# Transformer layer: softmax attention, then top-two routed expert feed-forward, post-norm

A Trainium2 kernel in raw Bass, and a series of changes to it. Each change is traced through the code, then its result is given.

The kernel first runs attention chunk by chunk (four tiles of 128 tokens): the tensor engine forms scores and value products, ScalarE takes exponentials and copies, DVE does maxima and statistics, and Pool raises variances to the power -0.5. The normalised rows are kept in `x1_all` and scattered by Pool to per-expert regions of `routed`. An expert phase then walks groups of four row tiles loaded by SP, applies two products with a normalisation and GELU between them, and scatters results to `chosen`. A final phase adds each token's two expert rows to `x1_all`, normalises again and stores. Every engine runs its own program, and counted semaphores order all of them; on DVE, `Chain` counts steps on `dve_chain` so that `sync()` can wait for earlier DVE results.

## The inputs

The reference program's inputs, by name, type and shape:

~~~text
L0_attn_x: float32 [8, 1024, 128]
L0_attn_w_q: float32 [128, 128]
L0_attn_b_q: float32 [128]
L0_attn_w_k: float32 [128, 128]
L0_attn_b_k: float32 [128]
L0_attn_w_v: float32 [128, 128]
L0_attn_b_v: float32 [128]
L0_attn_w_out: float32 [128, 128]
L0_attn_b_out: float32 [128]
L0_ffn_Wr: float32 [128, 16]
L0_ffn_br: float32 [16]
L0_ffn_W1: float32 [16, 128, 128]
L0_ffn_b1: float32 [16, 128]
L0_ffn_g1: float32 [16, 128]
L0_ffn_be1: float32 [16, 128]
L0_ffn_W2: float32 [16, 128, 128]
L0_ffn_b2: float32 [16, 128]
~~~

## The kernel

This version passes the check below. Parts that the changes do not touch are left out, as marked.

~~~python
from contextlib import ExitStack
import concourse.bass as bass
from concourse import mybir
F32 = mybir.dt.float32
F32R = mybir.dt.float32r
BF16 = mybir.dt.bfloat16
I32 = mybir.dt.int32
U32 = mybir.dt.uint32
ALU = mybir.AluOpType
ACT = mybir.ActivationFunctionType
AX = mybir.AxisListType
P = 128
EPS = 1e-5
def wait(engine, sem, value):
    if isinstance(value, int) and value <= 0:
        return
    engine.wait_ge(sem, value)
class Chain:
    def __init__(self, engine, sem):
        self.engine, self.sem, self.base, self.steps = engine, sem, 0, 0
    def then(self, instruction):
        instruction.then_inc(self.sem, 1)
        self.steps += 1
    def sync(self, behind=0):
        wait(self.engine, self.sem, self.base + self.steps - behind)
    def enter(self, per_iteration, i):
        self.outer, self.per = self.base + self.steps, per_iteration
        self.base, self.steps = self.outer + i * per_iteration, 0
    def leave(self, iterations):
        assert self.steps == self.per, self.steps
        self.base, self.steps = self.outer + iterations * self.per, 0
class Group:
    def __init__(self, number, fours, quarter):
        self.number, self.fours, self.quarter = number, fours, quarter
        self.parity, self.pairs = quarter % 2, 2 * fours + quarter // 2
    def ahead(self, d):
        q = self.quarter + d
        return Group(self.number + d, self.fours + q // 4, q % 4)
    def within(self, groups):
        return not isinstance(self.number, int) or 0 <= self.number < groups
# ... lines 41 to 53 left out
def post_ln_moe_layer(nc, x, w_q, b_q, w_k, b_k, w_v, b_v, w_out, b_out,
                      w_r, b_r, w_1, b_1, g_1, be_1, w_2, b_2, out):
    NB, S, D = x.shape
    E = w_r.shape[1]
    H = w_1.shape[2]
    N = NB * S
    TILES = S // P
    CHUNK = 4
    CHUNKS = NB * TILES // CHUNK
    CW = CHUNK * P
    KT = S // P
    assert D == P and H == P and TILES == 2 * CHUNK and NB % 2 == 0
    SCALE = float(D) ** -0.5
    REGION = N + P
    ROW = D + 4
    EXPERT_TILES = -(-(2 * N // P + E) // CHUNK) * CHUNK
    GROUPS = EXPERT_TILES // CHUNK
    assert GROUPS % 4 == 0 and GROUPS >= 12 and EXPERT_TILES <= 2 * P
    with ExitStack() as ctx, ExitStack() as late:
        def sb(name, shape, dt=F32, stack=None):
            return (stack or ctx).enter_context(nc.sbuf_tensor(name, shape, dt))
        def sem(name):
            return ctx.enter_context(nc.semaphore(name))
        routed = nc.dram_tensor("routed_rows", [E * REGION, ROW], F32).ap()
        chosen = nc.dram_tensor("expert_rows", [2 * N, D], F32).ap()
        x_v = x.rearrange("n (p j) d -> n p j d", p=P)
        out_v = out.rearrange("n (p c j) d -> n c p j d", p=P, c=2)
        chosen_v = chosen.rearrange("(n p c j k) d -> n c p j k d", n=NB, p=P, c=2, k=2)
        ident = sb("ident", [P, P])
        partition = sb("partition", [P, 1])
# ... lines 84 to 89 left out
        ones = sb("ones", [P, P])
        x1_all = sb("x1_all", [P, CHUNKS, CHUNK, D])
        g_rows = sb("g_rows", [E, 2, H])
        g_cols = sb("g_cols", [P, 2, E])
        minus_half = sb("minus_half", [P, CHUNK])
# ... lines 95 to 99 left out
        var = sb("var", [P, 2, CHUNK])
        minus_mean = sb("minus_mean", [P, 2, CHUNK])
        shift = sb("shift", [P, 2, CHUNK])
        rstd = sb("rstd", [P, 2, CHUNK])
        stats = sb("stats", [P, 2, CHUNK, 6])
        mean_var = sb("mean_var", [P, 2, CHUNK, 2])
# ... lines 106 to 112 left out
        with ExitStack() as early:
            def sb1(name, shape, dt=F32):
                return sb(name, shape, dt, early)
# ... lines 116 to 130 left out
            row_ids = sb1("row_ids", [P, 2, CHUNK])
            x_tok = [sb1(f"x_tok{i}", [P, TILES, D]) for i in range(2)]
            xT = sb1("xT", [P, S])
            qkT_hi = [[sb1(f"{n}T_hi{i}", [P, S], F32R) for n in "qk"] for i in range(2)]
# ... lines 135 to 143 left out
            summed = sb1("summed", [P, CHUNK, D])
            x1 = [sb1(f"x1_{i}", [P, CHUNK, ROW]) for i in range(2)]
            x1T = sb1("x1T", [P, CW])
            logits = sb1("logits", [P, CHUNK, E])
# ... lines 148 to 160 left out
        def sb2(name, shape, dt=F32):
            return sb(name, shape, dt, late)
# ... lines 163 to 176 left out
        scores = [ctx.enter_context(nc.psum_tensor(f"scores{i}", [P, 2, 512], F32)) for i in range(2)]
        turned = ctx.enter_context(nc.psum_tensor("turned", [P, 2, 512], F32))
        value_sum = ctx.enter_context(nc.psum_tensor("value_sum", [P, 512], F32))
        work = ctx.enter_context(nc.psum_tensor("work", [P, 512], F32))
        (weights_in, consts_in, expert_in, gains_in, iota_done, ident_ready, setup_pe, setup_dve,
         proj_filled, proj_split, proj_taken, scores_ready, max_ready, probs_ready, turned_ready,
         pT_ready, values_ready, attnT_copied, attn_ready, attn_taken,
         var_ready, rstd_ready, x1_ready, x1_turned, x1T_ready, logits_ready, logits_taken,
         mask_ready, exp_ready, rank_ready, rank_taken, place_ready, pad_ready, pad_in,
         table_pe, table_ready, pool_const, cols_ready) = [sem(n) for n in (
             "weights_in consts_in expert_in gains_in iota_done ident_ready setup_pe setup_dve "
             "proj_filled proj_split proj_taken scores_ready max_ready probs_ready turned_ready "
             "pT_ready values_ready attnT_copied attn_ready attn_taken "
             "var_ready rstd_ready x1_ready x1_turned x1T_ready logits_ready logits_taken "
             "mask_ready exp_ready rank_ready rank_taken place_ready pad_ready pad_in "
             "table_pe table_ready pool_const cols_ready").split()]
        x_in = [sem(f"x_in{i}") for i in range(2)]
        res_in = [sem(f"res_in{i}") for i in range(2)]
        scattered = [sem(f"scattered{i}") for i in range(2)]
        x1_kept = sem("x1_kept")
        rows_in = [sem(f"rows_in{i}") for i in range(4)]
        (in_turned, inT_ready, hidden_ready, ev_ready, er_ready, normed_ready, norm_turned,
# ... lines 199 to 203 left out
        pair_in = [sem(f"pair_in{i}") for i in range(2)]
        pair_mixed, fv_ready, fr_ready, shift_ready, final_ready = [
            sem(n) for n in "pair_mixed fv_ready fr_ready shift_ready final_ready".split()]
        final_out = [sem(f"final_out{i}") for i in range(2)]
        dve_chain, dve_held, pool_held = sem("dve_chain"), sem("dve_held"), sem("pool_held")
        BATCH_LOOPS = (NB - 4) // 2
        def projection_bank(n, j):
            if isinstance(n, int) and n == 0:
                return (turned[:, 0, :], turned[:, 1, :], scores[0][:, 0, :], scores[0][:, 1, :],
                        scores[1][:, 0, :], scores[1][:, 1, :])[j % 6]
            return work
        def live(chunk):
            return not isinstance(chunk, int) or chunk >= 0
        block = ctx.enter_context(nc.Block())
        def expert_registers(engine, name, groups):
            return [engine.alloc_register(f"{name}{i}") for i in range(CHUNK * groups)]
        def load_experts(engine, registers, group):
            n = len(registers)
            engine.load(registers, tile_table[0:1, bass.ds(group * CHUNK, n)])
            return [engine.snap(r, min_val=0, max_val=E - 1) for r in registers]
        @block.sync
        def _(sp):
            for i, w in enumerate((w_q, w_k, w_v, w_out)):
                sp.dma_start(w_rows[i][:], w).then_inc(weights_in, 16)
            sp.dma_start(x_tok[0][:], x_v[0]).then_inc(x_in[0], 16)
            for dst, b in ((bq, b_q), (bk, b_k), (bv, b_v)):
                sp.dma_start(dst[:], b.rearrange("(d a) -> d a", a=1)).then_inc(consts_in, 16)
            sp.dma_start(bout_bc[:], b_out.rearrange("(a d) -> a d", a=1).to_broadcast([P, D])).then_inc(consts_in, 16)
            sp.dma_start(wr_sb[:], w_r).then_inc(consts_in, 16)
            sp.dma_start(br_bc[:], b_r.rearrange("(a d) -> a d", a=1).to_broadcast([P, E])).then_inc(consts_in, 16)
            sp.dma_start(g_rows[:, 0, :], g_1).then_inc(gains_in, 16)
            sp.dma_start(g_rows[:, 1, :], be_1).then_inc(gains_in, 16)
            sp.dma_start(x_tok[1][:], x_v[1]).then_inc(x_in[1], 16)
            sp.dma_start(w1_sb[:], w_1.rearrange("e i h -> i e h")).then_inc(expert_in, 16)
            sp.dma_start(w2_sb[:], w_2.rearrange("e i h -> i e h")).then_inc(expert_in, 16)
            sp.dma_start(b1_bc[:], b_1.rearrange("(a e) h -> a e h", a=1).to_broadcast([P, E, H])).then_inc(expert_in, 16)
            sp.dma_start(b2_row[:], b_2.rearrange("(a e) h -> a e h", a=1)).then_inc(expert_in, 16)
            def batch(n, p, load=True):
                for c in range(2):
                    wait(sp, attn_taken, 2 * n + c - 1)
                    sp.dma_start(x_res[c][:], x_v[n][:, CHUNK * c:CHUNK * (c + 1), :]).then_inc(res_in[c], 16)
                if load:
                    wait(sp, proj_filled, 8 * n + 2)
                    sp.dma_start(x_tok[p][:], x_v[n + 2]).then_inc(x_in[p], 16)
            batch(0, 0)
            with sp.Fori(0, BATCH_LOOPS) as i:
                batch(2 * i + 1, 1)
                batch(2 * i + 2, 0)
            batch(NB - 3, 1)
            batch(NB - 2, 0, load=False)
            batch(NB - 1, 1, load=False)
            ends = [sp.alloc_register(f"end{i}") for i in range(4)]
            sp.wait_ge(pad_ready, 1)
            for e0 in range(0, E, 4):
                sp.load(ends, base_i[0:1, e0:e0 + 4])
                for i, r in enumerate(ends):
                    e = e0 + i
                    start = sp.snap(r, min_val=e * REGION, max_val=e * REGION + N)
                    sp.dma_start(routed[bass.ds(start, P), :], pad_row[:]).then_inc(pad_in, 16)
            sp.wait_ge(table_ready, 1)
            sp.wait_ge(pad_in, 16 * E)
            for c in range(2):
                sp.wait_ge(scattered[c], 16 * 2 * CHUNK * (CHUNKS // 2))
            row_registers = [sp.alloc_register(f"row{i}") for i in range(CHUNK)]
            def rows(g):
                if not g.within(GROUPS):
                    return
                sp.load(row_registers, tile_table[0:1, bass.ds(g.number * CHUNK + 2 * P, CHUNK)])
                wait(sp, in_turned, g.number - 3)
                wait(sp, ev_ready, g.number - 3)
                for t, r in enumerate(row_registers):
                    row = sp.snap(r, min_val=0, max_val=E * REGION - P)
                    sp.dma_start(row_in[g.quarter][:, t, :],
                                 routed[bass.ds(row, P), :]).then_inc(rows_in[g.quarter], 16)
            walk_groups(sp, GROUPS, rows, 0, 0)
            for p in range(2):
                sp.wait_ge(delivered[p], 16 * CHUNK * (GROUPS // 2))
            def pair_rows(n, c):
                wait(sp, pair_mixed, 2 * n + c - 1)
                sp.dma_start(pair[c][:], chosen_v[n][c]).then_inc(pair_in[c], 16)
            def store(n, c):
                sp.wait_ge(final_ready, 2 * n + c + 1)
                sp.dma_start(out_v[n][c], final[c][:]).then_inc(final_out[c], 16)
# ... lines 287 to 289 left out
            pair_rows(1, 1)
            with sp.Fori(0, NB - 2) as n:
                for c in range(2):
                    store(n, c)
                    pair_rows(n + 2, c)
            for n in range(NB - 2, NB):
                for c in range(2):
                    store(n, c)
            for c in range(2):
                sp.wait_ge(final_out[c], 16 * NB)
        @block.gpsimd
        def _(pool):
            def hold():
                pool.sem_inc(pool_held, 1)
            pool.iota(iota_i[:, 0:P], [[1, P]], base=0, channel_multiplier=0).then_inc(iota_done, 1)
            pool.iota(iota_i[:, P:P + 1], [[1, 1]], base=0, channel_multiplier=1).then_inc(iota_done, 1)
            pool.memset(minus_half[:], -0.5).then_inc(pool_const, 1)
            pool.memset(ones_h[:], 1.0).then_inc(pool_const, 1)
            pool.memset(pad_row[:], 0.0).then_inc(pool_const, 1)
            pool.memset(x1[0][:], 0.0).then_inc(pool_const, 1)
            pool.memset(x1[1][:], 0.0).then_inc(pool_const, 1)
            pool.wait_ge(pool_const, 5)
            def scale(C):
                pool.wait_ge(var_ready, C + 1)
                pool.tensor_tensor(rstd[:, 0, :], var[:, 0, :], minus_half[:], ALU.pow).then_inc(rstd_ready, 1)
                pool.wait_ge(rstd_ready, 2 * C + 1)
                pool.tensor_tensor(shift[:, 0, :], minus_mean[:, 0, :], rstd[:, 0, :], ALU.mult).then_inc(rstd_ready, 1)
            def keep(C, c):
                pool.wait_ge(x1_ready, C + 1)
                pool.tensor_copy(x1_all[:, bass.ds(C, 1), :, :].rearrange("p a t d -> p (a t) d"),
                                 x1[c][:, :, 0:D]).then_inc(x1_kept, 1)
            def scatter(C, c):
                pool.wait_ge(place_ready, C + 1)
                hold()
                for t in range(CHUNK):
                    for s in range(2):
                        pool.indirect_dma_start(
                            routed, bass.IndirectOffsetOnAxis(ap=place[c][:, s, t:t + 1], axis=0),
                            x1[c][:, t, :], None).then_inc(scattered[c], 16)
            scale(0)
            keep(0, 0)
            with pool.Fori(0, CHUNKS // 2 - 1) as i:
                for c in range(2):
                    scale(2 * i + c + 1)
                    keep(2 * i + c + 1, 1 - c)
                    scatter(2 * i + c, c)
            scale(CHUNKS - 1)
            keep(CHUNKS - 1, 1)
            scatter(CHUNKS - 2, 0)
            scatter(CHUNKS - 1, 1)
            def expert_step(g):
                if g.within(GROUPS):
                    pool.wait_ge(ev_ready, g.number + 1)
                    wait(pool, normed_ready, g.number - 1)
                    pool.tensor_tensor(rstd[:, g.parity, :], var[:, g.parity, :], minus_half[:],
                                       ALU.pow).then_inc(er_ready, 1)
                g = g.ahead(-2)
                if g.within(GROUPS):
                    pool.wait_ge(result_taken, g.number + 1)
                    hold()
                    for t in range(CHUNK):
                        pool.indirect_dma_start(
                            chosen, bass.IndirectOffsetOnAxis(ap=dest[g.quarter][:, t:t + 1], axis=0),
                            row_out[g.parity][:, t, :], None, bounds_check=2 * N - 1,
                            oob_is_err=False).then_inc(delivered[g.parity], 16)
            walk_groups(pool, GROUPS, expert_step, 0, 2)
            def mix(k, n, c):
                pool.wait_ge(pair_in[c], 16 * (n + 1))
                wait(pool, fv_ready, k - 1)
                pool.tensor_tensor(mixed[c][:], pair[c][:, :, 0, :], pair[c][:, :, 1, :],
                                   ALU.add).then_inc(pair_mixed, 1)
            def final_scale(k, c):
                pool.wait_ge(fv_ready, k + 1)
                wait(pool, final_ready, k - 1)
                pool.tensor_tensor(rstd[:, c, :], var[:, c, :], minus_half[:], ALU.pow).then_inc(fr_ready, 1)
            for k in range(4):
                mix(k, k // 2, k % 2)
                if k >= 2:
                    final_scale(k - 2, k % 2)
            with pool.Fori(0, NB - 2) as i:
                for c in range(2):
                    mix(2 * i + 4 + c, i + 2, c)
                    final_scale(2 * i + 2 + c, c)
            for c in range(2):
                final_scale(2 * NB - 2 + c, c)
        @block.tensor
        def _(pe):
            pe.wait_ge(weights_in, 64)
            pe.wait_ge(ident_ready, 1)
            for i, src in enumerate((0, 1, 3)):
                mm = pe.transpose(work[:, i * P:(i + 1) * P], w_rows[src][:], ident[:])
            mm.then_inc(setup_pe, 1)
            def values_setup():
                pe.wait_ge(setup_dve, 2)
                pe.matmul(value_sum[:, 0:D], w_rows[2][:], woutT[:], start=True, stop=True)
                pe.matmul(value_sum[:, D:2 * D], bv_cols[:], woutT[:], start=True, stop=True)
                pe.wait_ge(gains_in, 32)
                for i in range(2):
                    mm = pe.transpose(value_sum[:, 2 * D + i * E:2 * D + (i + 1) * E], g_rows[:, i, :],
                                      ident[0:E, 0:E])
                mm.then_inc(setup_pe, 1)
                pe.wait_ge(setup_dve, 5)
            def three_passes(dst, a_hi, a_lo, b_hi, b_lo, start=True, stop=True):
                pe.matmul(dst, a_hi, b_hi, start=start, stop=False)
                pe.matmul(dst, a_hi, b_lo, start=False, stop=False)
                return pe.matmul(dst, a_lo, b_hi, start=False, stop=stop)
            def project(n, m, p, j):
# ... lines 397 to 399 left out
                if j < 2:
                    pe.wait_ge(x_in[p], 16 * (m + 1))
                    for t in range(CHUNK):
                        mm = pe.transpose(bank[:, t * P:(t + 1) * P], x_tok[p][:, h * CHUNK + t, :], ident[:])
                elif j < 6:
                    k = (j - 2) // 2
# ... lines 406 to 414 left out
            def score(s, p, j):
                wait(pe, probs_ready, s - 1)
                q = slice(j * P, (j + 1) * P)
                for h in range(2):
                    k = slice(h * CW, (h + 1) * CW)
                    mm = three_passes(scores[j % 2][:, h, :], qkT_hi[p][0][:, q], qkT_lo[p][0][:, q],
                                      qkT_hi[p][1][:, k], qkT_lo[p][1][:, k])
                mm.then_inc(scores_ready, 1)
# ... lines 423 to 431 left out
            def weigh(C, c, vp, r):
                if r == 0:
                    pe.wait_ge(pT_ready, 8 * (C + 1))
                    wait(pe, attnT_copied, C)
                for k in (2 * r, 2 * r + 1):
                    mm = pe.matmul(value_sum[:], v[vp][:, k, :], pT[c][:, k, :], start=(k == 0), stop=(k == KT - 1))
                if r == 3:
                    mm.then_inc(values_ready, 1)
            def turn_back(C):
                pe.wait_ge(attnT_copied, C + 1)
                for t in range(CHUNK):
                    mm = pe.transpose(work[:, t * P:(t + 1) * P], attnT[:, t * P:(t + 1) * P], ident[:])
                mm.then_inc(attn_ready, 1)
            def turn_x1(C, c):
                pe.wait_ge(x1_ready, C + 1)
                for t in range(CHUNK):
                    mm = pe.transpose(work[:, t * P:(t + 1) * P], x1[c][:, t, 0:D], ident[:])
                mm.then_inc(x1_turned, 1)
            def router(C):
                pe.wait_ge(x1T_ready, C + 1)
                for t in range(CHUNK):
                    mm = pe.matmul(work[:, t * E:(t + 1) * E], x1T[:, t * P:(t + 1) * P], wr_sb[:],
                                   start=True, stop=True)
                mm.then_inc(logits_ready, 1)
# ... lines 456 to 517 left out
            with pe.Fori(0, BATCH_LOOPS) as i:
                batch(2 * i + 2, i + 1, 0)
                batch(2 * i + 3, i + 1, 1)
            batch(NB - 2, NB // 2 - 1, 0)
            batch(NB - 1, NB // 2 - 1, 1, score_next=False, project_next=False)
            for C in (CHUNKS, CHUNKS + 1):
                for r in range(4):
                    if C == CHUNKS:
                        weigh(C - 1, 1, 1, r)
                    work_free(C, r)
                    route(C, C % 2, r)
            work_free(CHUNKS + 2, 0)
            rank_picks(CHUNKS - 1)
            pe.wait_ge(cols_ready, 2)
            for i in range(4):
                mm = pe.matmul(work[0:1, i * P:(i + 1) * P], tile_cols[:, i:i + 1], ident[:], start=True, stop=True)
            mm.then_inc(table_pe, 1)
            pe.wait_ge(cols_ready, 4)
            for i in range(2):
                mm = pe.matmul(value_sum[:, i * P:(i + 1) * P], expert_cols[:, i, :], ident[:], start=True, stop=True)
            mm.then_inc(table_pe, 1)
            pe.wait_ge(table_ready, 1)
            pe.wait_ge(expert_in, 64)
            registers = expert_registers(pe, "expert", 3)
            def turn_rows(g):
                pe.wait_ge(rows_in[g.quarter], 16 * CHUNK * (g.fours + 1))
                wait(pe, inT_ready, g.number - 1)
                for t in range(CHUNK):
                    mm = pe.transpose(scores[g.parity][:, 0, t * P:(t + 1) * P], row_in[g.quarter][:, t, 0:D], ident[:])
                mm.then_inc(in_turned, 1)
            def first_product(g, experts):
                p = g.parity
                pe.wait_ge(inT_ready, g.number + 1)
                wait(pe, ev_ready, g.number - 1)
                for t in range(CHUNK):
                    mm = pe.matmul(scores[p][:, 1, t * H:(t + 1) * H], inT[p][:, t * P:(t + 1) * P],
                                   w1_sb[:, bass.ds(experts[t], 1), :], start=True, stop=True)
                mm.then_inc(hidden_ready, 1)
            def turn_hidden(g):
                p = g.parity
                pe.wait_ge(normed_ready, g.number + 1)
                for t in range(CHUNK):
                    mm = pe.transpose(turned[:, p, t * P:(t + 1) * P], normed[p][:, t, :], ident[:])
                mm.then_inc(norm_turned, 1)
            def second_bias(g, experts):
                wait(pe, result_taken, g.number - 1)
                dst = (value_sum, work)[g.parity]
                for t in range(CHUNK):
                    pe.matmul(dst[:, t * D:(t + 1) * D], ones[0:1, :], b2_row[0:1, bass.ds(experts[t], 1), :],
                              start=(t == 0), stop=False)
            def second_product(g, experts):
                pe.wait_ge(actT_ready, g.number + 1)
                dst = (value_sum, work)[g.parity]
                for t in range(CHUNK):
                    mm = pe.matmul(dst[:, t * D:(t + 1) * D], actT[g.parity][:, t * P:(t + 1) * P],
                                   w2_sb[:, bass.ds(experts[t], 1), :], start=False, stop=(t == CHUNK - 1))
                mm.then_inc(result_ready, 1)
            def expert_step(g):
                last, after = g.ahead(-1), g.ahead(1)
                if isinstance(g.number, int):
                    start = min(max(last.number, 0), GROUPS - 3)
                    skip = last.number - start
                else:
                    start, skip = last.number, 0
                experts = load_experts(pe, registers, start)
                if last.within(GROUPS):
                    experts_last = experts[CHUNK * skip:]
                if after.within(GROUPS):
                    experts_after = experts[CHUNK * (skip + 2):]
                if last.within(GROUPS):
                    turn_hidden(last)
                    second_bias(last, experts_last)
                if after.within(GROUPS):
                    first_product(after, experts_after)
                if g.ahead(2).within(GROUPS):
                    turn_rows(g.ahead(2))
                if last.within(GROUPS):
                    second_product(last, experts_last)
            walk_groups(pe, GROUPS, expert_step, 2, 1)
        @block.scalar
        def _(act):
# ... lines 599 to 612 left out
            def exponent(s, j, zp):
                act.wait_ge(max_ready, s + 1)
                wait(act, turned_ready, 2 * (s - 1))
                act.activation(probs[j % 2][:], scores[j % 2][:].rearrange("p a b -> p (a b)"), ACT.Exp,
                               bias=minus_max[:, j % 2:j % 2 + 1],
                               accum_out=total[:, zp * TILES + j:zp * TILES + j + 1]).then_inc(probs_ready, 1)
            def take_turned(s, C, c, r):
                if r == 0:
                    wait(act, values_ready, C - 1)
                for h in range(2):
                    act.wait_ge(turned_ready, 2 * s + h + 1)
                    act.copy(pT[c][:, 4 * h:4 * h + 4, r * P:(r + 1) * P],
                             turned[:, h, :].rearrange("p (k q) -> p k q", k=4)).then_inc(pT_ready, 1)
            def copy_values(C):
                act.wait_ge(values_ready, C + 1)
                wait(act, attn_ready, C)
                act.copy(attnT[:], value_sum[:]).then_inc(attnT_copied, 1)
            def normalise(C, c, k):
                act.wait_ge(rstd_ready, 2 * C + 2)
                wait(act, scattered[c], 16 * 2 * CHUNK * k)
                for t in range(CHUNK):
                    a = act.activation(x1[c][:, t, 0:D], summed[:, t, :], ACT.Identity,
                                       bias=shift[:, 0, t:t + 1], scale=rstd[:, 0, t:t + 1])
                a.then_inc(x1_ready, 1)
            def route(C, c, r, k):
                if r == 1 and live(C - 3):
# ... lines 639 to 642 left out
                if r == 2 and live(C - 2):
                    act.wait_ge(x1_turned, C - 1)
                    wait(act, logits_ready, C - 2)
                    act.copy(x1T[:], work[:]).then_inc(x1T_ready, 1)
                if r == 3 and live(C - 1) and (not isinstance(C, int) or C <= CHUNKS):
                    copy_values(C - 1)
            def batch(n, p, score_next=True, project_next=True):
# ... lines 650 to 665 left out
            with act.Fori(0, BATCH_LOOPS) as i:
                batch(2 * i + 2, 0)
                batch(2 * i + 3, 1)
            batch(NB - 2, 0)
            batch(NB - 1, 1, score_next=False, project_next=False)
            for C in (CHUNKS, CHUNKS + 1):
                for r in range(4):
                    route(C, C % 2, r, NB - 1)
            route(CHUNKS + 2, 0, 1, None)
            act.preload_act_table(ACT.Gelu)
            act.wait_ge(table_ready, 1)
            registers = expert_registers(act, "expert", 1)
            def take_rows(g):
                act.wait_ge(in_turned, g.number + 1)
                wait(act, hidden_ready, g.number - 1)
                act.copy(inT[g.parity][:], scores[g.parity][:, 0, :]).then_inc(inT_ready, 1)
            def gelu(g, experts):
                p = g.parity
                act.wait_ge(norm_turned, g.number + 1)
                for t in range(CHUNK):
                    a = act.activation(actT[p][:, t * P:(t + 1) * P], turned[:, p, t * P:(t + 1) * P], ACT.Gelu,
                                       bias=g_cols[:, 1, bass.ds(experts[t], 1)],
                                       scale=g_cols[:, 0, bass.ds(experts[t], 1)])
                a.then_inc(actT_ready, 1)
# ... lines 690 to 700 left out
            def expert_step(g):
                if g.ahead(-2).within(GROUPS):
                    weigh_results(g.ahead(-2))
                last = g.ahead(-1)
                if last.within(GROUPS):
                    gelu(last, load_experts(act, registers, last.number))
                if g.ahead(2).within(GROUPS):
                    take_rows(g.ahead(2))
            walk_groups(act, GROUPS, expert_step, 2, 2)
            def final_rows(k, n, c):
                act.wait_ge(shift_ready, k + 1)
                wait(act, final_out[c], 16 * n)
                for t in range(CHUNK):
                    a = act.activation(final[c][:, t, :], x1_all[:, bass.ds(k, 1), t, :].rearrange("p a d -> p (a d)"),
                                       ACT.Identity, bias=shift[:, c, t:t + 1], scale=rstd[:, c, t:t + 1])
                a.then_inc(final_ready, 1)
# ... lines 717 to 722 left out
        def _(dve):
            chain = Chain(dve, dve_chain)
            then, sync = chain.then, chain.sync
            def hold():
                dve.sem_inc(dve_held, 1)
            dve.wait_ge(iota_done, 2)
# ... lines 729 to 749 left out
            then(dve.tensor_scalar(bq[:], bq[:], SCALE, None, ALU.mult))
            dve.tensor_scalar(bv_cols[:], ones[:], bv[:, 0:1], None, ALU.mult).then_inc(setup_dve, 1)
            sync()
            def take_values_setup():
                dve.wait_ge(setup_pe, 2)
                dve.tensor_copy(wvo[:], value_sum[:, 0:D]).then_inc(setup_dve, 1)
                dve.tensor_tensor(bvo_bc[:], value_sum[:, D:2 * D], bout_bc[:], ALU.add).then_inc(setup_dve, 1)
                dve.tensor_copy(g_cols[:], value_sum[:, 2 * D:2 * D + 2 * E].rearrange("p (a e) -> p a e", a=2))\
                    .then_inc(setup_dve, 1)
                dve.wait_ge(setup_dve, 5)
# ... lines 760 to 775 left out
            def maximum(s, j):
                dve.wait_ge(scores_ready, s + 1)
                dve.tensor_reduce(minus_max[:, j % 2:j % 2 + 1], scores[j % 2][:], AX.XY, ALU.max,
                                  negate=True).then_inc(max_ready, 1)
# ... lines 780 to 829 left out
            def take_ranks(C, c):
                dve.wait_ge(rank_ready, C + 1)
                then(dve.tensor_tensor(base[:, 1 - c, :], base[:, c, :], work[:, CHUNK * E:(CHUNK + 1) * E], ALU.add))
                dve.tensor_tensor(rank[:], work[:, 0:CHUNK * E].rearrange("p (t e) -> p t e", t=CHUNK),
                                  base[:, c:c + 1, :].to_broadcast([P, CHUNK, E]), ALU.add).then_inc(rank_taken, 1)
            def place_rows(C, c):
# ... lines 836 to 838 left out
                for s in range(2):
                    then(dve.tensor_tensor(rank_k[:, s], picked[:, s], rank[:], ALU.mult))
                sync(behind=2)
                then(dve.reciprocal(gate_sum[:, 1, :], gate_sum[:, 0, :]))
                then(dve.tensor_copy(x1[c][:, :, D:D + 1], row_ids[:, c, :].rearrange("p (t a) -> p t a", a=1)))
                then(dve.tensor_copy(x1[c][:, :, D + 1:D + 2], top_f[:, :, 1:2]))
                sync(behind=2)
                then(dve.tensor_tensor(gate_p[:], expd[:, :, E:E + 2],
                                       gate_sum[:, 1, :].rearrange("p (t a) -> p t a", a=1).to_broadcast([P, CHUNK, 2]),
                                       ALU.mult))
                then(dve.tensor_reduce(place_f[:], rank_k[:], AX.X, ALU.add))
                sync(behind=1)
# ... lines 851 to 858 left out
                sync()
                dve.tensor_tensor(x1[c][:, :, D + 2:D + 4], gate_p[:],
                                  gate_sum[:, 3, :].rearrange("p (t a) -> p t a", a=1).to_broadcast([P, CHUNK, 2]),
                                  ALU.mult).then_inc(place_ready, 1)
            def route_before(C, c, r, zp, k):
                if r == 0 and live(C - 3):
                    pick_experts(C - 3, 1 - c)
                if r == 1 and live(C - 2):
                    attention_rows(C - 2, c, zp, k)
                if r == 2 and live(C - 3):
                    take_ranks(C - 3, 1 - c)
            def route_after(C, c, r):
                if r == 2 and live(C - 3):
                    place_rows(C - 3, 1 - c)
# ... lines 873 to 898 left out
            chain.leave(BATCH_LOOPS)
            batch(NB - 2, 0)
            batch(NB - 1, 1, score_next=False, project_next=False)
            for C in (CHUNKS, CHUNKS + 1):
                for r in range(4):
                    route_before(C, C % 2, r, 1, NB - 1)
                    route_after(C, C % 2, r)
            pick_experts(CHUNKS - 1, 1)
            take_ranks(CHUNKS - 1, 1)
            place_rows(CHUNKS - 1, 1)
            sync()
            end = base[:, 0, :]
# ... lines 911 to 938 left out
            then(dve.tensor_tensor(per_tile2[:], per_tile[:],
                                   tiles.rearrange("p (a e) -> p a e", a=1).to_broadcast([P, 2, E]), ALU.mult))
            then(dve.tensor_reduce(tile_cols[:, 0:2], per_tile[:], AX.X, ALU.add))
            sync()
# ... lines 943 to 946 left out
            sync()
            then(dve.tensor_scalar(tab[:, 7, 0:2], tab[:, 7, 0:2], float(P), None, ALU.mult))
            sync()
            then(dve.scalar_tensor_tensor(out=tab[:, 6, 0:2], in0=tile_cols[:, 0:2], scalar=float(REGION),
                                          in1=tab[:, 7, 0:2], op0=ALU.mult, op1=ALU.add))
            sync()
            dve.tensor_scalar(tile_cols[:, 2:4], tab[:, 6, 0:2], base[:, 0, E - 1:E], None,
                              ALU.min).then_inc(cols_ready, 1)
            dve.tensor_scalar(tile_cols[:, 0:2], tile_cols[:, 0:2], float(E - 1), None,
                              ALU.min).then_inc(cols_ready, 1)
            dve.wait_ge(cols_ready, 2)
            for i in range(2):
                dve.tensor_scalar(expert_cols[:, i, :], ones[:], tile_cols[:, i:i + 1], None,
                                  ALU.mult).then_inc(cols_ready, 1)
            dve.wait_ge(table_pe, 1)
            dve.tensor_copy(tile_table[:], work[0:1, :]).then_inc(table_ready, 1)
            dve.wait_ge(table_pe, 2)
            then(dve.tensor_copy(expert_of_tile[:], value_sum[:, 0:2 * P]))
            dve.wait_ge(table_ready, 1)
            dve.wait_ge(expert_in, 64)
            sync()
            registers = expert_registers(dve, "expert", 1)
            def hidden_rows(g, experts):
                p, q = g.parity, g.quarter
                dve.wait_ge(hidden_ready, g.number + 1)
                wait(dve, normed_ready, g.number - 1)
                for t in range(CHUNK):
                    then(dve.tensor_tensor(hidden[p][:, t, :], scores[p][:, 1, t * H:(t + 1) * H],
                                           b1_bc[:, bass.ds(experts[t], 1), :].rearrange("p a h -> p (a h)"), ALU.add))
                column_of = lambda i: row_in[q][:, :, D + i]
                then(dve.tensor_tensor(is_second[:], column_of(1),
                                       expert_of_tile[:, bass.ds(g.number * CHUNK, CHUNK)], ALU.is_equal))
                sync(behind=1)
                for t in range(CHUNK):
                    then(dve.bn_stats(stats[:, p, t, :], hidden[p][:, t, :]))
                sync(behind=CHUNK)
                then(dve.tensor_tensor(dest_f[:], is_second[:], column_of(0), ALU.add))
                then(dve.tensor_tensor(gate_part[:, 0, :], is_second[:], column_of(3), ALU.mult))
                then(dve.tensor_tensor(gate_part[:, 1, :], is_second[:], column_of(2), ALU.mult))
                sync(behind=3)
                hold()
                for t in range(CHUNK):
                    then(dve.bn_aggr(mean_var[:, p, t, :], stats[:, p, t, :]))
                sync(behind=CHUNK)
                if not isinstance(g.number, int) or g.number >= 4:
                    dve.wait_ge(delivered[p], 16 * CHUNK * (g.pairs - 1))
                then(dve.tensor_copy(dest[q][:], dest_f[:]))
                then(dve.tensor_tensor(gate_part[:, 2, :], column_of(2), gate_part[:, 1, :], ALU.subtract))
                sync(behind=2)
                dve.tensor_scalar(var[:, p, :], mean_var[:, p, :, 1], EPS, None, ALU.add).then_inc(ev_ready, 1)
                sync()
                dve.tensor_tensor(gate[q][:], gate_part[:, 0, :], gate_part[:, 2, :], ALU.add).then_inc(gate_ready, 1)
            def norm_rows(g):
                p = g.parity
                dve.wait_ge(er_ready, g.number + 1)
                wait(dve, norm_turned, g.number - 1)
                for t in range(CHUNK):
                    a = dve.tensor_scalar(normed[p][:, t, :], hidden[p][:, t, :], mean_var[:, p, t, 0:1],
                                          rstd[:, p, t:t + 1], ALU.subtract, ALU.mult)
                a.then_inc(normed_ready, 1)
            def expert_step(g):
                if g.within(GROUPS):
                    experts = load_experts(dve, registers, g.number)
                if g.ahead(-1).within(GROUPS):
                    norm_rows(g.ahead(-1))
                if g.within(GROUPS):
                    hidden_rows(g, experts)
            per_step = 3 * CHUNK + 6
            walk_groups(dve, GROUPS, expert_step, 0, 1,
                        enter=lambda i: chain.enter(4 * per_step, i), leave=chain.leave)
            def final_rows(k):
                return x1_all[:, bass.ds(k, 1), :, :].rearrange("p a t d -> p (a t) d")
            def final_statistics(k, c):
                dve.wait_ge(pair_mixed, k + 1)
                then(dve.tensor_tensor(final_rows(k), mixed[c][:], final_rows(k), ALU.add))
                sync()
                hold()
                rows = final_rows(k)
                for t in range(CHUNK):
                    then(dve.bn_stats(stats[:, c, t, :], rows[:, t, :]))
                sync()
                hold()
                for t in range(CHUNK):
                    then(dve.bn_aggr(mean_var[:, c, t, :], stats[:, c, t, :]))
                wait(dve, fr_ready, k - 1)
                sync()
                dve.tensor_scalar(var[:, c, :], mean_var[:, c, :, 1], EPS, None, ALU.add).then_inc(fv_ready, 1)
                wait(dve, shift_ready, k - 1)
                then(dve.tensor_scalar(minus_mean[:, c, :], mean_var[:, c, :, 0], -1.0, None, ALU.mult))
            def final_shift(k, c):
                dve.wait_ge(fr_ready, k + 1)
                wait(dve, final_ready, k - 1)
                sync(behind=0)
                dve.tensor_tensor(shift[:, c, :], minus_mean[:, c, :], rstd[:, c, :], ALU.mult).then_inc(shift_ready, 1)
            for k in range(4):
                if k >= 2:
                    final_shift(k - 2, k % 2)
                final_statistics(k, k % 2)
            with dve.Fori(0, NB - 2) as i:
                chain.enter(2 * (2 * CHUNK + 2), i)
                for c in range(2):
                    final_shift(2 * i + 2 + c, c)
                    final_statistics(2 * i + 4 + c, c)
            chain.leave(NB - 2)
            for c in range(2):
                final_shift(2 * NB - 2 + c, c)
_INS = ["L0_attn_x", "L0_attn_w_q", "L0_attn_b_q", "L0_attn_w_k", "L0_attn_b_k", "L0_attn_w_v", "L0_attn_b_v",
        "L0_attn_w_out", "L0_attn_b_out", "L0_ffn_Wr", "L0_ffn_br", "L0_ffn_W1", "L0_ffn_b1", "L0_ffn_g1",
        "L0_ffn_be1", "L0_ffn_W2", "L0_ffn_b2"]
def kernel(**inputs):
# ... lines 1057 to 1062 left out
    for name in _INS:
        a = _np.ascontiguousarray(inputs[name])
        arrays[f"in_{name}_dram"] = a
        args.append(nc.dram_tensor(f"in_{name}_dram", a.shape, _mybir.dt.from_np(a.dtype), kind="ExternalInput").ap())
    shape = inputs["L0_attn_x"].shape
    out = nc.dram_tensor("out_0_dram", shape, _mybir.dt.float32, kind="ExternalOutput").ap()
# ... lines 1069 to 1072 left out
~~~

## The check

Each version is built for the chip and then run in the instruction-level simulator with its race detector on. The run must end, and the outputs must be finite and agree with the reference within bounds. A version can fail by a data race (a PSUM bank conflict among them), a semaphore race, a deadlock, NaN or inf, wrong values, a read of memory that it has not written, or a refusal by the build. The simulator fills memory that was never written with NaN and refuses most reads of bytes that still belong to an earlier tile.

## Change 1, to the kernel above

~~~diff
--- before.py
+++ after.py
@@ -963,7 +963,6 @@
             dve.wait_ge(table_pe, 2)
             then(dve.tensor_copy(expert_of_tile[:], value_sum[:, 0:2 * P]))
             dve.wait_ge(table_ready, 1)
-            dve.wait_ge(expert_in, 64)
             sync()
             registers = expert_registers(dve, "expert", 1)
             def hidden_rows(g, experts):
@@ -1020,7 +1019,6 @@
                 dve.wait_ge(pair_mixed, k + 1)
                 then(dve.tensor_tensor(final_rows(k), mixed[c][:], final_rows(k), ALU.add))
                 sync()
-                hold()
                 rows = final_rows(k)
                 for t in range(CHUNK):
                     then(dve.bn_stats(stats[:, c, t, :], rows[:, t, :]))
~~~

The change removes DVE's wait for `expert_in` to reach 64 before the expert groups, and the `hold()` between the add and the `bn_stats` calls in `final_statistics`. Two things are to be checked: whether DVE's reads of `b1_bc` in `hidden_rows` remain ordered behind the loads that increment `expert_in`, and whether the `bn_stats` reads of `x1_all` remain ordered behind the add that writes those rows.

`b1_bc` is the third of four loads that each raise `expert_in` by 16, so 64 means that all four have landed. DVE reads it in `hidden_rows`, behind `dve.wait_ge(hidden_ready, g.number + 1)`. In the printed code `hidden_ready` is raised only by the last matmul of `first_product`, and the tensor engine passes `pe.wait_ge(expert_in, 64)` before its first expert group. A `hidden_ready` of 1 thus already stands behind 64 on `expert_in`, so every read of `b1_bc` is ordered, and an engine still waits for those increments.

In `final_statistics` the add is issued through `then`, so it raises `dve_chain` and counts as a step. The `sync()` that stays waits for all steps, the add included, before the first `bn_stats`. The Trainium skill's VectorE page names such a semaphore as one cure for a stale same-engine read after write. The deleted `hold()` only raises `dve_held`, on which no printed line waits. It is no chain step either: a call still adds 1 + 4 + 4 + 1 = 10, matching `2 * CHUNK + 2`. The rows are written before they are read.

Verdict: it passes the check.

Result: the version passed the check.

## Change 2, to the kernel above

~~~diff
--- before.py
+++ after.py
@@ -537,7 +537,6 @@
                 mm = pe.matmul(value_sum[:, i * P:(i + 1) * P], expert_cols[:, i, :], ident[:], start=True, stop=True)
             mm.then_inc(table_pe, 1)
             pe.wait_ge(table_ready, 1)
-            pe.wait_ge(expert_in, 64)
             registers = expert_registers(pe, "expert", 3)
             def turn_rows(g):
                 pe.wait_ge(rows_in[g.quarter], 16 * CHUNK * (g.fours + 1))
~~~

The change removes the tensor engine's wait for `expert_in` to reach 64 before the expert groups, leaving DVE's own wait in place. Two things are to be checked: whether the reads of `b2_row` and `w2_sb` in `second_bias` and `second_product` are ordered behind their loads, and whether the reads of `w1_sb` by the earliest `first_product` calls are ordered behind its load.

`turn_hidden(last)` waits for `normed_ready` at `g.number + 1`, and `second_bias` and `second_product` of that group follow it in the tensor engine's program. `normed_ready` is raised by DVE's `norm_rows`, which comes after `dve.wait_ge(expert_in, 64)`. Four loads of 16 make 64, so `b2_row` and `w2_sb` have landed before either is read.

`first_product` for groups 0 and 1 has no path through that DVE wait: `wait(pe, ev_ready, g.number - 1)` asks for -1 and 0. It does wait for `inT_ready`, which follows `in_turned`, which follows `turn_rows` and its wait for `rows_in` at 64, four row loads of 16. The next loads on that semaphore need `in_turned` at 1 (at 2 for group 1), so this 64 is a full count.

SP issues the `w1_sb` load earlier than the row loads, and each spans 128 partitions, hence 16 DMA engines. The Trainium skill's DMA page states that an engine's semaphore write lands after every earlier write of that engine, so `w1_sb` is in place. DVE's wait keeps an engine behind the `expert_in` increments.

Verdict: it passes the check.

Result: the version passed the check.

## Change 3, on top of change 1

~~~diff
--- before.py
+++ after.py
@@ -537,7 +537,6 @@
                 mm = pe.matmul(value_sum[:, i * P:(i + 1) * P], expert_cols[:, i, :], ident[:], start=True, stop=True)
             mm.then_inc(table_pe, 1)
             pe.wait_ge(table_ready, 1)
-            pe.wait_ge(expert_in, 64)
             registers = expert_registers(pe, "expert", 3)
             def turn_rows(g):
                 pe.wait_ge(rows_in[g.quarter], 16 * CHUNK * (g.fours + 1))
~~~

The change removes the tensor engine's wait for `expert_in` to reach 64, in a version where DVE no longer has that wait. Two things are to be checked: whether the reads of `w1_sb` in `first_product` are ordered behind its load by some remaining wait, and whether DVE's reads of `b1_bc` in `hidden_rows` are ordered behind the load of `b1_bc`.

`first_product` waits for `inT_ready`, which follows `in_turned` and so `turn_rows`, which waits for `rows_in` at 64, the full count of four row loads. SP issues those after the `w1_sb` load, and both use 128 partitions, hence 16 DMA engines. By the Trainium skill's DMA page an engine's semaphore write lands after all its earlier writes, so `w1_sb` is in place when it is read.

`b1_bc` is loaded by SP before the row loads too. DVE reads it after `hidden_ready`, which the same `first_product` raises, so that data is also ordered.

The semaphore itself decides. Four loads raise `expert_in` by 16 each, to 64. In the version it starts from, DVE no longer waits on it, and `pe.wait_ge(expert_in, 64)` was the only printed wait left. With that line deleted, none remains; SP's closing waits are on `final_out`. The program ends with `expert_in` raised to 64 and no engine waiting on it, which is a semaphore race. By that page's rule the data traced above is still ordered; the rule broken is the check's.

Verdict: it fails with a semaphore race.

Result: the version failed with a semaphore race.

~~~text
SemaphoreRace: The program ends on core 0 but no engine of the core is ordered after these semaphore increments. Wait for each on core 0 before the program ends (a plain Pool drain also waits for Pool's own DMAs):
  semaphore $102 expert_in: SP (I-69) (incremented it to 64)
~~~

## Change 4, to the kernel above

~~~diff
--- before.py
+++ after.py
@@ -312,12 +312,6 @@
             def scale(C):
                 pool.wait_ge(var_ready, C + 1)
                 pool.tensor_tensor(rstd[:, 0, :], var[:, 0, :], minus_half[:], ALU.pow).then_inc(rstd_ready, 1)
-                pool.wait_ge(rstd_ready, 2 * C + 1)
-                pool.tensor_tensor(shift[:, 0, :], minus_mean[:, 0, :], rstd[:, 0, :], ALU.mult).then_inc(rstd_ready, 1)
-            def keep(C, c):
-                pool.wait_ge(x1_ready, C + 1)
-                pool.tensor_copy(x1_all[:, bass.ds(C, 1), :, :].rearrange("p a t d -> p (a t) d"),
-                                 x1[c][:, :, 0:D]).then_inc(x1_kept, 1)
             def scatter(C, c):
                 pool.wait_ge(place_ready, C + 1)
                 hold()
@@ -327,14 +321,11 @@
                             routed, bass.IndirectOffsetOnAxis(ap=place[c][:, s, t:t + 1], axis=0),
                             x1[c][:, t, :], None).then_inc(scattered[c], 16)
             scale(0)
-            keep(0, 0)
             with pool.Fori(0, CHUNKS // 2 - 1) as i:
                 for c in range(2):
                     scale(2 * i + c + 1)
-                    keep(2 * i + c + 1, 1 - c)
                     scatter(2 * i + c, c)
             scale(CHUNKS - 1)
-            keep(CHUNKS - 1, 1)
             scatter(CHUNKS - 2, 0)
             scatter(CHUNKS - 1, 1)
             def expert_step(g):
@@ -358,20 +349,25 @@
                 wait(pool, fv_ready, k - 1)
                 pool.tensor_tensor(mixed[c][:], pair[c][:, :, 0, :], pair[c][:, :, 1, :],
                                    ALU.add).then_inc(pair_mixed, 1)
-            def final_scale(k, c):
+            def scale(k, c):
                 pool.wait_ge(fv_ready, k + 1)
                 wait(pool, final_ready, k - 1)
                 pool.tensor_tensor(rstd[:, c, :], var[:, c, :], minus_half[:], ALU.pow).then_inc(fr_ready, 1)
-            for k in range(4):
-                mix(k, k // 2, k % 2)
-                if k >= 2:
-                    final_scale(k - 2, k % 2)
+                pool.wait_ge(fr_ready, 2 * k + 1)
+                pool.tensor_tensor(shift[:, c, :], minus_mean[:, c, :], rstd[:, c, :],
+                                   ALU.mult).then_inc(fr_ready, 1)
+            def pair_of_chunks(n):
+                mix(2 * n + 1, n, 1)
+                scale(2 * n, 0)
+                mix(2 * n + 2, n + 1, 0)
+                scale(2 * n + 1, 1)
+            mix(0, 0, 0)
+            pair_of_chunks(0)
             with pool.Fori(0, NB - 2) as i:
-                for c in range(2):
-                    mix(2 * i + 4 + c, i + 2, c)
-                    final_scale(2 * i + 2 + c, c)
-            for c in range(2):
-                final_scale(2 * NB - 2 + c, c)
+                pair_of_chunks(i + 1)
+            mix(2 * NB - 1, NB - 1, 1)
+            scale(2 * NB - 2, 0)
+            scale(2 * NB - 1, 1)
         @block.tensor
         def _(pe):
             pe.wait_ge(weights_in, 64)
~~~

The change takes the `shift` multiply and `keep` out of Pool's routing phase, and in its final phase adds a `shift` multiply with a second `fr_ready` increment and reorders the calls. Two things are to be checked: whether `rstd_ready` reaches the `2 * C + 2` that `normalise` waits for, and whether `x1_all` is written before `final_statistics` reads it.

`scale(C)` now raises `rstd_ready` once, so Pool supplies CHUNKS increments in all, while `normalise` still waits for `2 * C + 2`, which is 2 * CHUNKS for the last chunk. Chunk 0 is short already: it waits for 2 and `scale(0)` gives 1. The second can come only from `scale(1)`, behind `var_ready` at 2, the variance of chunk 1's attention rows. Those pass through `turn_back(1)`, which waits for `attnT_copied` at 2, raised by ScalarE's `copy_values(1)` at C = 2, r = 3. Ahead of that, at r = 2, ScalarE waits for `x1_turned` at 1. `turn_x1(0)` raises it after `x1_ready` reaches 1, and `normalise(0)` raises `x1_ready`. The circle closes at chunk 0, and the run deadlocks.

`x1_all` was written by `keep`, which is gone; `final_statistics` adds in place, so its first read would take memory that no printed line has written. That is a second fault. It lies after the expert phase, which the stopped routing phase never lets begin.

Verdict: it deadlocks.

Result: the version deadlocked.

~~~text
DeadlockException: Deadlock detected!
simulate(): machine quiescent with 17 timeline(s) still parked — deadlock:
  core 0 I-1519: parked on SemWait { wait: SyncWait { sync_type: semaphore, id: 110, ant_name: Some("proj_taken"), wait_mode: sem_ge_imm, wait_value: Some(19), wait_reg: None }, receive_overhead_ns: 12 }
  core 0 I-4459: parked on SemWait { wait: SyncWait { sync_type: semaphore, id: 121, ant_name: Some("rstd_ready"), wait_mode: sem_ge_imm, wait_value: Some(2), wait_reg: None }, receive_overhead_ns: 8 }
  core 0 I-4460: parked on DeviceAcquire { device: Engine { engine: Activation, component: WAIT_STAGE }, role: OTHER, parts: DeviceParts { mask: 65535, mode: 0 } }
  core 0 I-4461: parked on DeviceAcquire { device: Engine { engine: Activation, component: WAIT_STAGE }, role: OTHER, parts: DeviceParts { mask: 65535, mode: 0 } }
[cut]
~~~
